# A change to a kernel

A Trainium2 kernel in raw Bass. Each change is traced through the code before it is run; then its result is given, and at the end why.

## The kernel

This version passes the check below. Parts that the changes do not touch are left out, as marked.

~~~python
from contextlib import ExitStack
import numpy as np
import concourse.bass as bass
from concourse import mybir
F32 = mybir.dt.float32
BF16 = mybir.dt.bfloat16
I32 = mybir.dt.int32
ALU = mybir.AluOpType
ACT = mybir.ActivationFunctionType
AX = mybir.AxisListType
NB = 16
T = 128
D = 256
TOK = NB * T
# ... lines 15 to 18 left out
        self.eng, self.fn, self.waits, self.signals, self.value, self.end = eng, fn, waits, False, 0, 0
# ... lines 20 to 30 left out
class Prog:
# ... lines 32 to 39 left out
        self.free, self.step = dict.fromkeys(self.ENGS, 0), 0
    def add(self, eng, fn, waits, cost=200):
        ws = list(flat(waits)) + self.pending[eng]
        self.pending[eng] = []
        for w in ws:
            if isinstance(w, Op):
                w.signals = True
        op = Op(eng, fn, ws)
        self.q[eng].append(op)
        op.end = self.free[eng] = cost + max(
            [self.free[eng]] + [self.LATENCY[w.eng] + w.end for w in ws
                                if isinstance(w, Op) and (w.eng, eng) != ("tensor", "tensor")])
        self.step = max(self.step, op.end)
        return op
# ... lines 54 to 56 left out
    def dma(self, group, out, in_, *waits, eng="sync"):
        group.n += 16
        sem = group.sem
        self.add(eng, lambda e: e.dma_start(out, in_).then_inc(sem, 16), waits).dma = True
        return group
    def stage_end(self):
        last = [self.q[e][-1] for e in ("tensor", "scalar", "vector", "gpsimd") if self.q[e]]
# ... lines 64 to 69 left out
    def mm(self, out, lhsT, rhs, start, stop, *waits, **kw):
        cost = self.per(rhs, 0.42 if rhs.dtype == BF16 else 1.68, 4)
        return self.add("tensor", lambda e: e.matmul(out, lhsT, rhs, start=start, stop=stop, **kw), waits, cost)
    def tr(self, out, in_, ident, *waits):
        return self.add("tensor", lambda e: e.transpose(out, in_, ident), waits, 161)
    def act(self, out, in_, func, *waits, **kw):
        return self.add("scalar", lambda e: e.activation(out, in_, func, **kw), waits, self.per(out, 0.75, 150))
    def elementwise(self, eng, fn, out, waits):
        return self.add(eng, fn, waits, self.per(out, {"vector": 1.05, "scalar": 0.75, "gpsimd": 2.3}[eng]))
    def tt(self, eng, out, a, b, op, *waits):
        return self.elementwise(eng, lambda e: e.tensor_tensor(out, a, b, op), out, waits)
    def ts(self, eng, out, in_, s1, s2, op0, op1, *waits):
        if s2 is None:
            return self.elementwise(eng, lambda e: e.tensor_scalar(out, in_, s1, None, op0), out, waits)
        return self.elementwise(eng, lambda e: e.tensor_scalar(out, in_, s1, s2, op0, op1), out, waits)
# ... lines 85 to 87 left out
    def cp(self, eng, out, in_, *waits):
        if eng == "scalar":
            return self.elementwise(eng, lambda e: e.copy(out, in_), out, waits)
        return self.elementwise(eng, lambda e: e.tensor_copy(out, in_), out, waits)
    def red(self, out, in_, op, *waits, **kw):
        return self.elementwise("vector", lambda e: e.tensor_reduce(out, in_, AX.X, op, **kw), in_, waits)
# ... lines 94 to 133 left out
    def done(self, n, *ops):
        self.readers[n] = list(flat(ops))
        self.open[n] = False
def interleave(k, units, width, apart=0):
    units, live, slots = list(units)[::-1], [], list(range(width))
    start = k.free["tensor"]
    while units or live:
        while units and slots:
            live.append([start, units.pop()(slots[0]), slots.pop(0)])
            start += apart
        u = min(live, key=lambda u: u[0])
        k.step = 0
        op = next(u[1], live)
        if op is live:
            live.remove(u)
            slots.append(u[2])
            continue
        u[0] = op.end if op else k.step or 1 + max(v[0] for v in live)
def split3(k, hi, mid, lo, x, r, tmp, *waits):
    o = k.cp("vector", hi, x, *waits)
# ... lines 154 to 158 left out
class Core:
    BASE = 16512
    def __init__(self, nc, ctx, ins):
        self.nc, self.ins = nc, ins
        k = self.k = Prog(nc, ctx)
        self.names, self.rb, self.used = 0, None, {}
        self.low = self.BASE
        self.X = self.at("X", [128, NB, D], F32)
        self.xT = self.at("xT", [128, 2, TOK], F32)
        self.ident = self.at("ident", [128, 128], F32)
# ... lines 169 to 173 left out
        self.R = self.at("R", [128, 4, D], F32)
        self.st = self.at("st", [128, 4, 12], F32)
# ... lines 176 to 178 left out
        self.ps = ctx.enter_context(nc.psum_tensor("ps", [128, 8, 512], F32))
# ... lines 180 to 195 left out
    def at(self, name, shape, dt, off=None):
        size = int(np.prod(shape[1:])) * (2 if dt == BF16 else 4)
        size = -(-size // 32) * 32
        if off is None:
            off = self.low
            self.low += size
        self.names += 1
        assert off + size <= 229360, (name, off + size)
        return self.nc.alloc_sbuf_tensor_at(f"{name}_{self.names}", list(shape), dt, offset=off)
# ... lines 205 to 207 left out
        self.rb = Ring(list(ids))
        self.rb.readers = [self.used.get(b, []) for b in self.rb.bufs]
    def bank(self):
        n, b, free = self.rb.take()
        return n, self.ps[:, b, :], free
    def accumulate(self, tag, total, lhs, w, *waits):
        n = self.count.get(tag, 0)
        self.count[tag] = n + 1
        for j in range(4):
            t = self.k.mm(self.ps[:, j // 2, 256 * (j % 2):256 * (j % 2) + 256], lhs(j), w,
                          n == 0 and j % 2 == 0, n == total - 1 and j % 2 == 1, *waits,
                          self.accfree if n == 0 else None, skip_group_check=True)
        return t, n == total - 1
# ... lines 221 to 226 left out
        n, p, free = self.bank()
# ... lines 228 to 234 left out
    def rsqrt(self, x, eps, w, *waits, scale=None):
        k = self.k
        y, v, a = w
        if scale is None:
            o = k.ts("vector", v, x, eps, None, ALU.add, None, *waits)
        else:
            o = k.ts("vector", v, x, scale, eps, ALU.mult, ALU.add, *waits)
        o = k.ts("vector", y.bitcast(I32), v.bitcast(I32), 1, None, ALU.logical_shift_right, None, o)
        o = k.ts("vector", y.bitcast(I32), y.bitcast(I32), -1.0, 1597463007.0, ALU.mult, ALU.add, o)
        for _ in range(3):
            o = k.stt(a, y, -0.5, y, ALU.mult, ALU.mult, o)
            o = k.tt("vector", a, a, v, ALU.mult, o)
            o = k.stt(y, a, 1.5, y, ALU.add, ALU.mult, o)
        return o
    def finish(self, g, residual, last=False):
        k = self.k
        R, st, w = self.R, self.st, self.rsq
# ... lines 252 to 269 left out
def bc(ap, n, inner=False):
    if inner:
        return ap.unsqueeze(2).broadcast_to([ap.shape[0], ap.shape[1], n])
    return ap.unsqueeze(1).broadcast_to([ap.shape[0], n, ap.shape[1]])
def g4(ap):
    return ap.rearrange("p (b t) -> p b t", b=4)
def conv(k, acc, p, w, bias, free, *waits):
    o = k.act(acc, p, ACT.Identity, free, *waits, scale=w[:, 3:4], bias=bias)
# ... lines 278 to 283 left out
    k, ins = c.k, c.ins
# ... lines 285 to 310 left out
    one = c.at("done", [64, 128], F32)
# ... lines 312 to 316 left out
        F = lambda name, *shape: c.at(f"d{name}{i}", [128, *shape], F32)
# ... lines 318 to 325 left out
    F = lambda name: [b[name] for b in bufs]
    KQ, acc, V, E = F("KQ"), F("acc"), F("V"), F("E")
    NT, RT, Tm, TT, Z = F("NT"), F("RT"), F("T"), F("TT"), F("Z")
    O, G, st, sw = F("O"), F("G"), F("st"), F("sw")
# ... lines 330 to 340 left out
        cols = slice(512 * g, 512 * g + 512)
        n, p, free = c.bank()
# ... lines 343 to 368 left out
    end = [pre] * SLOTS
    def unit(s, g, h):
        cols = slice(512 * g, 512 * g + 512)
# ... lines 372 to 384 left out
        bn, p, free = c.bank()
# ... lines 386 to 392 left out
        bn, p, t = project(3)
# ... lines 394 to 405 left out
        bn, p, t = project(2)
# ... lines 407 to 411 left out
        bn, p, free = c.bank()
# ... lines 413 to 434 left out
        bn, p, free = c.bank()
# ... lines 436 to 464 left out
        bn, p, free = c.bank()
# ... lines 466 to 471 left out
        bn, p, free = c.bank()
# ... lines 473 to 489 left out
        bn, p, free = c.bank()
# ... lines 491 to 497 left out
        end[s], last = c.accumulate(g, 16, lambda j: G[s][:, 128 * j:128 * j + 128], w["wo"][:, h, :], o, w["l2"])
# ... lines 499 to 503 left out
    interleave(c.k, (lambda s, g=g, h=h: unit(s, g, h) for g in range(4) for h in range(16)), SLOTS, APART)
# ... lines 505 to 510 left out
def project_cols(c, out, w, g, free, *waits):
    k = c.k
    for j in range(2):
        o = k.mm(out, w[:, j, :], c.xT[:, j, 512 * g:512 * g + 512], j == 0, j == 1, free,
                 c.xtready[4 * g:4 * g + 4], *waits)
    return o
def transpose4(c, eng, out, src, o, *waits):
    k = c.k
    bn, p, free = c.bank()
    for j in range(4):
        t = k.tr(p[:, 128 * j:128 * j + 128], src(j), c.ident[:, :], o, free)
    e = k.cp(eng, out, p, t, *waits)
    c.rb.done(bn, e)
    return e
def load_self(c):
    k, ins = c.k, c.ins
# ... lines 527 to 533 left out
def self_attention(c, w):
    k = c.k
    SL = 2
    QK = [c.at("aQK", [128, 2, 2, 512], F32) for _ in range(SL)]
    V = [c.at("aV", [128, 4, D], F32) for _ in range(SL)]
    S = [c.at("aS", [128, 4, T], F32) for _ in range(SL)]
    P = [c.at("aP", [128, 4, T], F32) for _ in range(SL)]
    PT = [c.at("aPT", [128, 512], F32) for _ in range(SL)]
    m = [c.at("am", [128, 12], F32) for _ in range(SL)]
    c.banks(range(8))
    end = [None] * SL
    def unit(s, g):
        st = end[s]
# ... lines 547 to 561 left out
        bn, p, free = c.bank()
# ... lines 563 to 574 left out
        pt = transpose4(c, "scalar", PT[s][:, :], lambda j: P[s][:, j, :], e, st)
# ... lines 576 to 588 left out
        for bn, _ in held:
            c.rb.done(bn, f)
        end[s] = [f, t]
    interleave(c.k, (lambda s, g=g: unit(s, g) for g in range(4)), SL)
def load_spline(c):
    k, ins = c.k, c.ins
# ... lines 595 to 601 left out
def spline(c, w):
# ... lines 603 to 605 left out
    XN, W, PR = (c.at(n, [128, 4, D], F32) for n in ("sXN", "sW", "sPR"))
# ... lines 607 to 611 left out
    cs, oc = (c.at(n, [128, 4, 8], F32) for n in ("scs", "soc"))
    m = c.at("sm", [128, 32], F32)
    st, sw = c.at("sst", [128, 4, 8], F32), c.at("ssw", [128, 12], F32)
    c.banks(range(8))
    V = "vector"
# ... lines 617 to 647 left out
        o2 = k.tt(V, PR[:, :, :].rearrange("p b (t j) -> p (b t) j", j=4),
                  XN[:, :, :].rearrange("p b (t j) -> p (b t) j", j=4),
                  bc(oh[:, bs, :].rearrange("p b t -> p (b t)"), 4, True), ALU.mult, o)
        o2 = k.red(xs[:, bs, :], PR[:, :, :].rearrange("p b (t j) -> p b j t", j=4), ALU.add, o2)
# ... lines 652 to 659 left out
    bn, p, free = c.bank()
# ... lines 661 to 675 left out
        bn, p, free = c.bank()
# ... lines 677 to 694 left out
        o1 = k.tt(V, v4(u), xs[:, bs, :], bc(mn, 4, True), ALU.subtract, gt)
# ... lines 696 to 712 left out
        def residual(b, R, free, o=o):
# ... lines 714 to 719 left out
def finish2(c, g, held, ready, release=True):
    f = c.finish(g, lambda b, R, free: c.k.tt("vector", R, rows2(c, held, g, b), c.X[:, b, :], ALU.add, ready, free))
    for bn, _ in held:
        c.rb.done(bn, f)
    return f
def transpose_rows(c, out, src, o, *waits):
# ... lines 726 to 728 left out
        bn, p, free = c.bank()
# ... lines 730 to 738 left out
    k, ins = c.k, c.ins
# ... lines 740 to 748 left out
def retention(c, w):
    k = c.k
    V_ = "vector"
    SL = 2
    F = lambda n, *s: [c.at("r" + n, [128, *s], F32) for _ in range(SL)]
    QE, KT, M1, M2 = F("QE", 2, 2, 512), F("KT", 2, 512), F("M1", 512), F("M2", 512)
    V, G, Rt = F("V", 4, D), F("G", 4, D), F("Rt", 16, T)
    Cn, Sq, GT = F("Cn", 4, D), F("Sq", 4, D), F("GT", 2, 512)
    m, sw = F("m", 128), F("sw", 192)
    c.banks(range(8))
    end = [None] * SL
    def unit(s, g):
        st = end[s]
        for n in range(2):
            for i in range(2):
                b1, p1, free = c.bank()
# ... lines 765 to 768 left out
                b2, p2, free = c.bank()
                t = project_cols(c, p2, w["w"][:, 2 * n + 1, :, 128 * i:128 * i + 128], g, free)
                a2 = k.tt(V_, g4(M2[s][:, :]), g4(p2), bc(w["xp"][:, 2 * n + 1, :], 4), ALU.mult, t)
# ... lines 772 to 792 left out
        for j in range(4):
# ... lines 794 to 805 left out
            for h in range(16):
                hs = slice(16 * h, 16 * h + 16)
# ... lines 808 to 836 left out
        end[s] = [finish2(c, g, held, t), t]
    interleave(c.k, (lambda s, g=g: unit(s, g) for g in range(4)), SL)
def qdq(c, x, s, waits, quant=None):
    k = c.k
    n = x.shape[1]
    V = "vector"
    am, sc, rc = s[:, 0:n], s[:, n:2 * n], s[:, 2 * n:3 * n]
    o = k.red(am, x, ALU.max, waits, apply_absolute_value=True)
    o = k.ts(V, sc, am, float(np.float32(1.0) / np.float32(127.0)), 1e-8, ALU.mult, ALU.max, o)
    o = k.add(V, lambda e: e.reciprocal(rc, sc), [o])
    last = None
    for j in range(n):
        q = k.ts(V, x[:, j, :], x[:, j, :], rc[:, j:j + 1], MAGIC, ALU.mult, ALU.add, o)
        last = q
    q = k.ts(V, x, x, MAGIC, 127.0, ALU.subtract, ALU.min, last)
    for j in range(n):
        last = k.ts(V, x[:, j, :], x[:, j, :], -127.0, sc[:, j:j + 1], ALU.max, ALU.mult, q)
    return last
def load_cross(c):
    k, ins = c.k, c.ins
# ... lines 857 to 868 left out
def cross_attention(c, w):
    k = c.k
    V_ = "vector"
    SL = 2
    F = lambda n, *s: [c.at("x" + n, [128, *s], F32) for _ in range(SL)]
# ... lines 874 to 876 left out
    QT, XT, KE, V = F("QT", 2, 512), F("XT", 2, 512), F("KE", 2, 2, 512), F("V", 4, D)
    XQ, P, PT, O = F("XQ", 4, D), F("P", 16, T), F("PT", 16 * T), F("O", 4, D)
# ... lines 879 to 886 left out
    end = [None] * SL
    def unit(s, g):
        st = end[s]
# ... lines 890 to 901 left out
        for i in range(2):
# ... lines 903 to 905 left out
            for r in range(2):
                ke = k.act(KE[s][:, i, r, :], p, ACT.Identity, t, st, b0, scale=w["par"][:, r:r + 1],
                           bias=bk[:, 2 * i + r:2 * i + r + 1])
# ... lines 909 to 920 left out
        pt = y = None
        for j in range(4):
            ts = slice(128 * j, 128 * j + 128)
            for r in range(4):
# ... lines 925 to 931 left out
                for h in range(4):
                    hh = 8 * (h // 2) + 2 * r + h % 2
                    n = 16 * j + hh
                    ex = k.act(P[s][:, hh, :], p[:, 128 * h:128 * h + 128], ACT.Exp, o, st, y, pt,
                               bias=mx[s][:, 0, n:n + 1], accum_out=mx[s][:, 1, n:n + 1])
                c.rb.done(bn, ex)
                yield
            hs = slice(16 * j, 16 * j + 16)
            r = k.add(V_, lambda e, hs=hs: e.reciprocal(mx[s][:, 2, hs], mx[s][:, 1, hs]), [ex, st])
            for q4 in range(4):
                pt = transpose4(c, V_ if q4 % 2 else "scalar", PT[s][:, 512 * q4:512 * q4 + 512],
# ... lines 943 to 968 left out
        end[s] = [finish2(c, g, held, t), t, y]
    interleave(c.k, (lambda s, g=g: unit(s, g) for g in range(4)), SL)
def load_gated(c):
    k, ins = c.k, c.ins
# ... lines 973 to 982 left out
def gated(c, w):
    k = c.k
    V_ = "vector"
    SL = 2
    G = [c.at("fG", [128, 512], F32) for _ in range(2)]
    H = [c.at("fH", [128, 6, 512], F32) for _ in range(SL)]
# ... lines 989 to 991 left out
    bsd = bc(w["sd"][:, :], 5)
    wd = k.ts("gpsimd", w["dn"][:, 0:5, :], w["dni"][:, 0:5, :], 128.0, None, ALU.subtract, None, w["l"])
    wd2 = k.ts("gpsimd", w["dn"][0:64, 5, :], w["dni"][0:64, 5, :], 128.0, None, ALU.subtract, None, w["l"])
    wd = k.tt("gpsimd", w["dn"][:, 0:5, :], w["dn"][:, 0:5, :], bsd, ALU.mult, wd, w["l"])
    wd = k.tt("gpsimd", w["dn"][0:64, 5, :], w["dn"][0:64, 5, :], w["sd"][0:64, :], ALU.mult, wd2)
    end = [None] * SL
    gfree = Ring(range(2))
    def unit(s, g):
        for n in range(6):
            M = 128 if n < 5 else 64
            cs = slice(128 * n, 128 * n + M)
            bn, p, free = c.bank()
            t = project_cols(c, p[0:M, :], w["gu"][:, 0, :, cs], g, free, wg)
            gi, _, gf = gfree.take()
            a = k.act(G[gi][0:M, :], p[0:M, :], ACT.Silu, t, gf, scale=w["s"][0:M, n:n + 1])
            c.rb.done(bn, a)
            bn, p, free = c.bank()
            t = project_cols(c, p[0:M, :], w["gu"][:, 1, :, cs], g, free)
            h = k.stt(H[s][0:M, n, :], p[0:M, :], w["s"][0:M, 6 + n:7 + n], G[gi][0:M, :], ALU.mult, ALU.mult,
                      t, a, end[s])
            c.rb.done(bn, h)
            gfree.done(gi, h)
            yield
        held = []
        for hh in range(2):
            bn, p, free = c.bank()
            for j in range(2):
                b = 2 * hh + j
                for n in range(6):
                    M = 128 if n < 5 else 64
                    t = k.mm(p[:, 256 * j:256 * j + 256], H[s][0:M, n, 128 * b:128 * b + 128], w["dn"][0:M, n, :],
                             n == 0, n == 5, h, wd, free)
            held.append((bn, p))
            yield
        end[s] = t
        finish2(c, g, held, t)
    interleave(c.k, (lambda s, g=g: unit(s, g) for g in range(4)), SL)
# ... lines 1029 to 1067 stand in the diff
            for j in range(2):
                t = project_rows(c, p[:, 256 * j:256 * j + 256], w["dn"][:, :, 0:256], 4 * g + 2 * h + j, 256, free, w["l"])
            pp.append((bn, p))
            for j in range(2):
# ... lines 1072 to 1174 stand in the diff
         "rp": c.at("hrp", [128, 2, 128], F32), "gm": c.at("hgm", [128, 1], F32), "l": k.loads()}
    k.dma(w["l"], w["par"][:, :], ins["c_par"])
    k.dma(w["l"], w["rp"][:, :, :], ins["c_rowpar"])
    k.dma(w["l"], w["gm"][:, :], ins["h_gamma"])
    k.dma(w["l"], w["ctx"][:, :, :], ins["ctx_2048"].rearrange("b t d -> t b d"))
    return w
def channels(c, w, gamma=False, last=False):
    k = c.k
    V_ = "vector"
    SL = 2
    F = lambda n, *s: [c.at("h" + n, [128, *s], F32) for _ in range(SL)]
    KE, VE, P, PT, m = F("KE", 2, D), F("VE", 2, 2, 128), F("P", 2, 8, D), F("PT", 2, 8, D), F("m", 3, 16)
    par4 = c.at("hpar4", [128, 2], F32)
    p4 = k.ts(V_, par4[:, :], w["par"][:, :], 0.25, None, ALU.mult, None, w["l"])
    c.banks(range(8))
    end = [None] * SL
    def unit(s, g):
        held = []
        for j in range(4):
            b = 4 * g + j
            st = end[s]
            for e in range(2):
                ke = k.act(KE[s][:, e, :], w["ctx"][:, b, :], ACT.Copy, w["l"], p4, st, scale=par4[:, e:e + 1])
            bn, p, free = c.bank()
            for nt in range(2):
                t = k.tr(p[:, 128 * nt:128 * nt + 128], w["ctx"][:, b, 128 * nt:128 * nt + 128], c.ident[:, :],
                         free, w["l"], c.c_ok)
            for e in range(2):
                ve = k.tt(V_, VE[s][:, :, e, :], p[:, 0:256].rearrange("p (n c) -> p n c", n=2), bc(w["rp"][:, e, :], 2),
# ... lines 1204 to 1206 left out
            for r in range(4):
                rs = slice(32 * r, 32 * r + 32)
                for mt in range(2):
                    bn, p, free = c.bank()
                    t = k.mm(p, c.X[rs, b, 128 * mt:128 * mt + 128], KE[s][rs, :, :].rearrange("p e n -> p (e n)"),
                             True, True, ke, free, c.xready[b])
                    i0 = 8 * mt + 2 * r
                    o = k.red(m[s][:, 0, i0:i0 + 2], p.rearrange("p (e n) -> p e n", e=2), ALU.max, t, st, negate=True)
                    for e in range(2):
                        ex = k.act(P[s][:, mt, 2 * r + e, :], p[:, 256 * e:256 * e + 256], ACT.Exp, o, st,
                                   bias=m[s][:, 0, i0 + e:i0 + e + 1], accum_out=m[s][:, 1, i0 + e:i0 + e + 1])
# ... lines 1218 to 1226 left out
                for nt in range(2):
# ... lines 1228 to 1232 left out
                    pt = k.cp("scalar" if nt else V_, PT[s][:, nt, 2 * r:2 * r + 2, :],
# ... lines 1234 to 1255 left out
    interleave(c.k, (lambda s, g=g: unit(s, g) for g in range(4)), SL)
# ... lines 1257 to 1259 left out
    k, ins = c.k, c.ins
# ... lines 1261 to 1266 left out
def ternary(c, w):
    k = c.k
    V_ = "vector"
    SL = 2
    F = lambda n, *s: [c.at("t" + n, [128, *s], F32) for _ in range(SL)]
    XN, st_, sw, m = F("XN", 4, D), F("st", 4, 8), F("sw", 12), F("m", 12)
    QB = [c.at("tQB", [128, 4, D], BF16) for _ in range(SL)]
    QT = [c.at("tQT", [128, 2, 512], BF16) for _ in range(SL)]
    G, PM, PT = F("G", 512), F("PM", 1024), F("PT", 8, 128)
# ... lines 1276 to 1279 left out
    end = [None] * SL
    def unit(s, g):
        st = end[s]
# ... lines 1283 to 1302 left out
        bn, p, free = c.bank()
# ... lines 1304 to 1312 left out
        pt = None
        for b in range(4):
            ts = slice(128 * b, 128 * b + 128)
            for h in range(2):
                hs = slice(512 * h, 512 * h + 512)
# ... lines 1318 to 1329 left out
            for h in range(2):
                pt = transpose4(c, V_ if h else "scalar", PT[s][:, 4 * h:4 * h + 4, :].rearrange("p n t -> p (n t)"),
# ... lines 1332 to 1343 left out
        end[s] = t
        finish2(c, g, held, t)
    interleave(c.k, (lambda s, g=g: unit(s, g) for g in range(4)), SL)
def load_quant(c):
    k, ins = c.k, c.ins
# ... lines 1349 to 1356 left out
def quant(c, w):
    k = c.k
    V_ = "vector"
    SL = 2
    F = lambda n, *s: [c.at("q" + n, [128, *s], F32) for _ in range(SL)]
# ... lines 1362 to 1369 left out
    for n, name in enumerate(("w1", "w2")):
        o = k.red(g1[:, n:n + 1], flat2[name], ALU.max, w["l"], apply_absolute_value=True)
        bn, p, free = c.bank()
# ... lines 1373 to 1375 left out
        bn, p, free = c.bank()
# ... lines 1377 to 1381 left out
        gs = k.ts(V_, g1[:, 8 + n:9 + n], g1[:, 4 + n:5 + n], 1.0 / 16129.0, None, ALU.mult, None, o)
# ... lines 1383 to 1385 left out
    end = [None] * SL
    def rowscale(am, sc, dq, n, o):
        o1 = k.add(V_, lambda e: e.reciprocal(sc, am), [o])
        o1 = k.ts(V_, sc, sc, 127.0, None, ALU.mult, None, o1)
        return o1, k.ts(V_, dq, am, g1[:, 8 + n:9 + n], None, ALU.mult, None, o1)
    def unit(s, g):
        st = end[s]
# ... lines 1393 to 1400 left out
        bn, p, free = c.bank()
# ... lines 1402 to 1410 left out
        for b in range(4):
            ts = slice(128 * b, 128 * b + 128)
            for h in range(2):
                hs = slice(512 * h, 512 * h + 512)
# ... lines 1415 to 1441 left out
        end[s] = t
# ... lines 1443 to 1446 left out
        for bn, _ in held:
            c.rb.done(bn, f)
    interleave(c.k, (lambda s, g=g: unit(s, g) for g in range(4)), SL)
def load_scan(c):
    k, ins = c.k, c.ins
# ... lines 1452 to 1463 left out
def scan(c, w):
    k = c.k
    V_ = "vector"
    SL = 4
    cb, dd, nw = (lambda i: w["s"][:, i:i + 1]), (lambda i: w["s"][:, 34 + i:35 + i]), (lambda i: w["s"][:, 66 + i:67 + i])
    hm = c.at("mhm", [128, TOK], BF16)
    lo = c.at("mlo", [64, TOK], BF16)
# ... lines 1471 to 1473 left out
    one = c.at("mone", [64, 128], F32)
    BC = c.at("mBC", [128, 2, 512], F32)
    CB = [c.at("mCB", [128, 4, T], F32) for _ in range(2)]
    SQ = [c.at("mSQ", [128, 512], F32) for _ in range(2)]
    sw = c.at("msw", [128, 16], F32)
    F = lambda n, *s: [c.at("m" + n, [128, *s], F32) for _ in range(SL)]
    acc, tn, Z = F("acc", 512), F("tn", 512), F("Z", 512)
    eoff = [c.low + 4096 * i for i in range(SL)]
    E = F("E", 2, 512)
    half = [c.at("mhalf", [64, 512], BF16, eoff[i] + 2048) for i in range(SL)]
    o = k.act(ah[:, 0:1], w["h"][:, 1:2], ACT.Exp, w["l"])
    a_ok = k.ts(V_, ah[:, 1:2], ah[:, 0:1], -1.0, None, ALU.mult, None, o)
# ... lines 1486 to 1492 left out
    end = [None] * SL
    dec, pre, sums, used, squared = {}, {}, {}, {g: [] for g in range(4)}, {}
    def steps(s, g):
        st = end[s]
        x, e, u, d, q = acc[s][0:64, :], tn[s][0:64, :], Z[s][0:64, :], E[s][0:64, 0, :], E[s][0:64, 1, :]
        gs = slice(512 * g, 512 * g + 512)
        bn, p, free = c.bank()
        t = project_cols(c, p[0:64, :], w["in"][:, :, 8448:8512], g, free, w["l"])
        o = k.ts(V_, x, p[0:64, :], w["h"][:, 0:1], None, ALU.add, None, t, st, w["l"])
        c.rb.done(bn, o)
        yield
        a = k.act(e, x, ACT.Abs, o, st)
        a = k.act(e, e, ACT.Exp, a, scale=-1.0)
        yield
        o = k.ts(V_, x, x, 0.0, None, ALU.max, None, a)
        o1 = k.ts(V_, u, e, 1.0, None, ALU.add, None, a, st)
        o2 = k.ts(V_, d, u, 1.0, None, ALU.subtract, None, o1, st)
        l = k.act(u, u, ACT.Ln, o2)
        o3 = k.ts(V_, q, d, 0.0, None, ALU.is_equal, None, o2, st)
        o3 = k.tt(V_, q, q, e, ALU.mult, o3)
        o2 = k.stt(d, d, 0.0, d, ALU.is_equal, ALU.add, o3)
        yield
        o2 = k.add(V_, lambda en: en.reciprocal(d, d), [o2], 3300)
        o2 = k.tt(V_, d, d, e, ALU.mult, o2)
        yield
        o2 = k.tt(V_, d, d, u, ALU.mult, o2, l)
        o2 = k.tt(V_, d, d, q, ALU.add, o2)
        dt = k.tt(V_, x, x, d, ALU.add, o2, o)
        o = k.ts(V_, e, x, ah[:, 1:2], None, ALU.mult, None, dt, a_ok)
        yield
        for j in range(4):
            b = 4 * g + j
            js = slice(128 * j, 128 * j + 128)
            sc = k.add(V_, lambda en, js=js: en.tensor_tensor_scan(
                u[:, js], one[:, :], e[:, js], 0.0, ALU.mult, ALU.add), [o, m1])
            bn, p, free = c.bank()
            t = k.tr(p[:, 0:64], u[:, js], c.ident[0:64, 0:64], sc, free)
            t = k.tr(p[:, 64:128], x[:, js], c.ident[0:64, 0:64], dt)
            c1 = k.ts(V_, col[:, b, 0, :], p[:, 0:64], -1.0, None, ALU.mult, None, t)
            c2 = k.ts(V_, col[:, b, 1, :], p[:, 64:128], 0.5, None, ALU.mult, None, t)
            c.rb.done(bn, c2)
            yield
        sp = split3(k, hm[0:64, gs], hm[64:128, gs], lo[:, gs], u, d, half[s][:, :], sc)
        dec[g] = [sp, c1, c2]
        end[s] = [sp, c2, t]
    def silu_conv(i, g, s, out, st):
        bn, p, free = c.bank()
# ... lines 1540 to 1547 left out
    def shared(s, g):
        st = [end[s], pre.get(g - 1)]
        o = yield from silu_conv(32, g, s, BC[:, 0, :], st)
        yield
        o2 = yield from silu_conv(33, g, s, BC[:, 1, :], [st, o])
        yield
        bn, p, free = c.bank()
        for j in range(4):
            js = slice(128 * j, 128 * j + 128)
            t = k.mm(p[:, js], BC[:, 0, js], BC[:, 1, js], True, True, o, o2, free)
        old = used[g - 2] if g > 1 else None
        q = k.stt(CB[g % 2][:, :, :], g4(p), 0.25, bc(c.tril[:, :], 4), ALU.mult, ALU.mult, t, old, c.c_ok)
        c.rb.done(bn, q)
        squared[g] = k.set("gpsimd", SQ[g % 2][:, :], 0.0, sums.get(g - 2))
        pre[g] = [q, t]
        end[s] = [o2, q, t]
    def unit(s, g, i):
        while g not in pre:
            yield
        st = end[s]
        bn, p, free = c.bank()
# ... lines 1569 to 1576 left out
        while g not in dec:
            yield
        M = []
        for e_ in range(2):
            h = 2 * i + e_
            gs = slice(512 * g, 512 * g + 512)
# ... lines 1583 to 1585 left out
            t = k.mm(g4(p), c.identb[:, :], bc(c.neg[:, :], 4), False, True)
            yield t
            for j in range(4):
                ex = k.act(E[s][:, e_, 128 * j:128 * j + 128], p[:, 128 * j:128 * j + 128], ACT.Exp, t, st,
                           bias=col[:, 4 * g + j, 0, h:h + 1])
            c.rb.done(bn, ex)
            yield t
            M.append(k.tt(V_ if e_ else "gpsimd", g4(E[s][:, e_, :]), g4(E[s][:, e_, :]), CB[g % 2][:, :, :],
                          ALU.mult, ex, pre[g]))
            yield x
        used[g] = used[g][-2 * SL:] + M
        bn, p, free = c.bank()
        for j in range(4):
            t = k.tr(p[:, 128 * j:128 * j + 128], acc[s][:, 128 * j:128 * j + 128], c.ident[:, :], x, free)
# ... lines 1600 to 1605 left out
        bn, p, free = c.bank()
# ... lines 1607 to 1612 left out
        c.rb.done(bn, y)
        y = k.stt(acc[s][:, :], acc[s][:, :], 0.5, Z[s][:, :], ALU.mult, ALU.mult, y, z)
        a = k.act(tn[s][:, :], acc[s][:, :], ACT.Square, y)
        squared[g] = k.tt("gpsimd", SQ[g % 2][:, :], SQ[g % 2][:, :], tn[s][:, :], ALU.add, a, squared[g])
        yield y
        t, last = c.accumulate(g, 32, lambda j: acc[s][:, 128 * j:128 * j + 128], w["wo"][:, i, :], y, wo_ok)
        end[s] = [t, squared[g]]
        if last:
            yield
            bn, p, free = c.bank()
            for j in range(4):
                sums[g] = k.mm(p[:, j:j + 1], SQ[g % 2][:, 128 * j:128 * j + 128], c.ones[:, 0:1], True, True, squared[g], free)
            r = c.rsqrt(p[:, 0:4], 1e-5, [sw[:, 4 * n:4 * n + 4] for n in range(3)], sums[g], scale=1.0 / 4096)
            c.rb.done(bn, r)
# ... lines 1627 to 1636 stand in the diff
    with ExitStack() as ctx:
        c = Core(nc, ctx, ins)
        k = c.k
        todo = STAGES if stages is None else [STAGES[i] for i in stages]
        for n, (load, run) in enumerate(todo):
            c.low = c.free0
            w = load(c)
            run(c, w)
            k.stage_end()
        lo = k.loads()
        for b in range(NB):
            k.dma(lo, out[b], c.X[:, b, :], c.xready[b])
        k.add("sync", lambda e: e.nop(), [lo])
        k.emit()
STAGES = [(load_delta, delta), (load_self, self_attention), (load_spline, spline),
# ... lines 1652 to 1654 left out
def _constants():
# ... lines 1656 to 1658 left out
    lv = np.zeros((128, 8, 128), np.float32)
    for n in range(7):
        z = 1 << n
        m = (t == s) * 1.0 - ((s // (2 * z) == t // (2 * z)) & ((s // z) % 2 == 1) & ((t // z) % 2 == 0))
        lv[:, n, :] = m.T if n == 0 else m
    d = 16
    xs = (np.arange(0, d, 2, dtype=np.float32) + np.float32(0.4 * d)) / np.float32(1.4 * d)
    pos = np.arange(128, dtype=np.float32)
    scale = xs[None, :] ** (pos[:, None] / np.float32(64))
    ang = pos[:, None] * (np.float32(1.0) / np.float32(10000.0) ** (np.arange(8, dtype=np.float32) / np.float32(8)))[None, :]
    sgn = np.tile(np.array([-1, 1], np.float32), 64)[:, None]
    tab = lambda m: np.tile(np.repeat(m, 2, 1).T, (8, 1)).astype(np.float32)
    sn, cs = np.sin(ang).astype(np.float32), np.cos(ang).astype(np.float32)
    inv = np.float32(1.0) / scale
    xpos = np.stack([tab(cs * scale), sgn * tab(sn * scale), tab(cs * inv), sgn * tab(sn * inv)], 1)
    gam = np.float32(1.0) - np.exp(np.linspace(np.log(1.0 / 32), np.log(1.0 / 64), 16, dtype=np.float32)).astype(np.float32)
    dec = np.where(t >= s, gam[:, None, None] ** np.maximum(t - s, 0).astype(np.float32)[None], np.float32(0))
    par = (i // 16 % 2)[:, None] == np.arange(2)[None, :]
    inv = np.float32(1.0) / np.float32(500000.0) ** (np.arange(0, 64, 2, dtype=np.float32) / np.float32(64))
    an = pos[:, None] * inv[None, :]
    tab2 = lambda m: np.tile(np.repeat(m, 2, 1).T, (2, 1))
    rope = np.stack([tab2(np.cos(an)), sgn * tab2(np.sin(an))], 1)
    return {
# ... lines 1682 to 1687 left out
        "c_neg": np.where(s > t, np.float32(-1e30), np.float32(0)).astype(np.float32),
        "c_tril": (s <= t).astype(np.float32),
        "c_levels": lv,
        "c_iota": np.broadcast_to(np.concatenate([np.arange(8), np.arange(64), np.arange(16), np.zeros(8)]).astype(np.float32),
                                  (128, 96)),
    }
def _layout(a):
    import numpy as np
    f = lambda n: np.asarray(a[n])
    L = {}
    cols = lambda v: v.reshape(-1, 128).T
    rows = lambda v: np.broadcast_to(v[None, :], (128, v.shape[0]))
    z16 = np.zeros((256, 16), np.float32)
    L["d_ab"] = np.concatenate([f("L0_attn_Wa"), z16, f("L0_attn_Wb"), z16], 1)
    zb = np.zeros(16, np.float32)
    L["d_abb"] = np.concatenate([f("L0_attn_ba"), zb, f("L0_attn_bb"), zb])[:, None]
    cw = [f(f"L0_attn_{n}conv_w").reshape(16, 128, 4).transpose(1, 0, 2).reshape(128, 64) for n in "qkv"]
    cb = [f(f"L0_attn_{n}conv_b").reshape(16, 128).T for n in "qkv"]
    L["d_small"] = np.concatenate(cw + cb + [f("L0_attn_ln_g")[:, None], f("L0_attn_ln_b")[:, None],
                                             np.zeros((128, 32), np.float32)], 1)
    L["a_w"] = np.stack([f(f"L0_xattn_W{n}").T for n in "qkv"])
    L["a_b"] = np.concatenate([cols(f("L0_xattn_bq")), cols(f("L0_xattn_bk"))], 1)
    L["a_bv"] = rows(f("L0_xattn_bv"))
    L["s_gb"] = np.stack([rows(f("L0_ffn_ln_gamma")), rows(f("L0_ffn_ln_beta"))], 1)
    L["s_sl"] = rows(f("L0_ffn_spline_slopes").reshape(-1)).reshape(128, 256, 16)
    L["s_tab"] = np.concatenate([f("L0_ffn_spline_bases").reshape(64, 64), f("L0_ffn_spline_slopes").reshape(64, 64),
                                 f("L0_ffn_output_scale")[:, None]], 1)
    nat = lambda n: f(f"L1_attn_W_{n}").transpose(1, 0, 2).reshape(256, 256)
    swap = lambda m: m.reshape(256, 128, 2)[:, :, ::-1].reshape(256, 256)
    L["r_w"] = np.stack([nat("Q"), swap(nat("Q")), nat("K"), swap(nat("K")), nat("V"), f("L1_attn_W_G"), f("L1_attn_W_O")])
    L["r_gn"] = np.stack([rows(f("L1_attn_gn_weight")), rows(f("L1_attn_gn_bias"))], 1)
    L["x_wkv"] = f("L1_xattn_wkv").T
    L["x_b"] = np.concatenate([cols(f("L1_xattn_bq")), cols(f("L1_xattn_bkv")[:256])], 1)
    L["x_bv"] = rows(f("L1_xattn_bkv")[256:])
    L["x_bp"] = f("L1_xattn_bp")[None, :]
    L["f_gate"], L["f_up"], L["f_down"] = (f(f"L1_ffn_wq_{n}").T for n in ("gate", "up", "down"))
    z64 = np.zeros(64, np.float32)
    L["f_s"] = np.concatenate([cols(np.concatenate([f(f"L1_ffn_s_{n}"), z64])) for n in ("gate", "up")], 1)
    L["f_sd"] = rows(f("L1_ffn_s_down"))
    wkd = f("L2_attn_w_kv_down").T
    kr = wkd[:, 64:]
# ... lines 1729 to 1739 stand in the diff
    L["t_dn"] = f("L2_ffn_W_d").T
    L["q_w1"], L["q_w2"] = f("L3_ffn_W1").T, f("L3_ffn_W2").T
    L["q_b1"], L["q_b2"] = rows(f("L3_ffn_B1")), rows(f("L3_ffn_B2"))
    L["m_in"], L["m_wo"] = f("L3_attn_W_in").T, f("L3_attn_W_out").T
    L["m_cw"] = f("L3_attn_conv_w").reshape(34, 128, 4).transpose(1, 0, 2)
    L["m_s"] = np.concatenate([cols(f("L3_attn_conv_b")), cols(np.repeat(f("L3_attn_D_param"), 64)),
                               cols(f("L3_attn_norm_w"))], 1)
    L["m_h"] = np.stack([f("L3_attn_dt_bias"), f("L3_attn_A_log")], 1)
    return L
_DIRECT = ["x", "L0_attn_Wq", "L0_attn_Wk", "L0_attn_Wv", "L0_attn_Wg", "L0_attn_Wo", "mask_BxSxS2_ff0", "L1_xattn_wq", "L1_xattn_wp", "ctx_2048"]
def kernel(**inputs):
    import numpy as _np
    import concourse.bacc as _bacc
    from concourse import mybir as _mybir
    from concourse.bass_utils import run_bass_kernel_spmd as _run
# ... lines 1755 to 1758 left out
    arrays, ins = {}, {}
# ... lines 1760 to 1762 left out
        ins[name] = nc.dram_tensor(f"in_{name}", a.shape, _mybir.dt.from_np(a.dtype), kind="ExternalInput").ap()
    out = nc.dram_tensor("out_0", (16, 128, 256), _mybir.dt.float32, kind="ExternalOutput").ap()
# ... lines 1765 to 1767 left out
~~~

## The check

Each version is built for the chip and then run in the instruction-level simulator with its race detector on. The run must end, and the outputs must be finite and agree with the reference within bounds. A version can fail by a data race, a semaphore race, a deadlock, NaN or inf, wrong values, a read of memory that it has not written, or a refusal by the build. The simulator fills memory that was never written with NaN and refuses most reads of bytes that still belong to an earlier tile. The race detector takes semaphore waits and drains, with what follows from them, as order. Queue order serves between TensorE's matmuls and transposes, except in the row-tile case below; on another engine it does not order a compute instruction's write after an earlier compute instruction's read, whatever the distance. It also counts as data races, when nothing orders them, two engines on one PSUM bank and 32-partition quadrant, reads included; two matmuls from different row tiles of one tiling mode into one bank and quadrant; and two Pool instructions in which different Q7 cores both read or both write the same 16 partitions, the cores being counted from each operand's start partition. A wait on an engine's compute instruction covers its earlier compute instructions. Most reads of SBUF or PSUM bytes last written under another tensor's name are refused, padding included.

## Change 1, to the kernel above

~~~diff
--- before.py
+++ after.py
@@ -1029,39 +1029,59 @@
 def load_latent(c):
     k, ins = c.k, c.ins
     w = {"dn": c.at("ldn", [128, 2, 512], F32), "nw": c.at("lnw", [128, 3], F32),
-         "qu": c.at("lqu", [128, 2, 4096], F32), "ku": c.at("lku", [64, 4096], F32),
+         "q": c.at("lq", [128, 2, 16, 128], F32), "sw": c.at("lsw", [128, 2, 1024], F32),
+         "qT": c.at("lqT", [128, 16, 192], F32), "kvT": c.at("lkvT", [128, 16, 2, 64], F32),
          "wo": c.at("lwo", [128, 16, D], F32), "cs": c.at("lcs", [128, 2, T], F32), "l": k.loads(), "l2": k.loads()}
     k.dma(w["l"], w["dn"][:, :, :], ins["l_dn"].rearrange("(c p) n -> p c n", p=128))
     k.dma(w["l"], w["nw"][:, :], ins["l_nw"])
     k.dma(w["l"], w["cs"][:, :, :], ins["c_rope"])
-    k.dma(w["l2"], w["qu"][:, 0, :], ins["l_qu"][0:128, :])
-    k.dma(w["l2"], w["qu"][0:64, 1, :], ins["l_qu"][128:192, :])
-    k.dma(w["l2"], w["ku"][:, :], ins["l_ku"])
+    k.dma(w["l2"], w["qT"][:, :, :], ins["l_qT"])
+    k.dma(w["l2"], w["kvT"][:, :, :, :], ins["l_kvT"])
+    for name in ("q", "sw"):
+        src = ins["l_" + name]
+        dst = w[name][:, :, :, :].rearrange("p c h n -> p c (h n)") if name == "q" else w[name][:, :, :]
+        k.dma(w["l2"], dst[:, 0, :], src[0:128, :])
+        k.dma(w["l2"], dst[0:64, 1, :], src[128:192, :])
     k.dma(w["l2"], w["wo"][:, :, :], ins["l_wo"].rearrange("(h p) n -> p h n", p=128))
     return w
 def latent(c, w):
     k = c.k
     V_ = "vector"
-    SL = 2
+    SL = 4
     SC = 192.0 ** -0.5
+    B = c.at("lB", [128, 8, D], F32)
+    G2 = lambda n, *s: [c.at("l" + n, [128, *s], F32) for _ in range(2)]
+    CN, CQ, KK, RA, RB = G2("CN", 4, 320), G2("CQ", 2, 512), G2("KK", 2, 512), G2("RA", 512), G2("RB", 512)
+    sg, sn = G2("sg", 8), G2("sn", 24)
     F = lambda n, *s: [c.at("l" + n, [128, *s], F32) for _ in range(SL)]
-    CN, CQ, CK, KR = F("CN", 4, 256), F("CQ", 2, 512), F("CK", 512), F("KR", 512)
-    sg, sw = F("sg", 8), F("sw", 24)
-    QR, M2 = F("QR", 512), F("M2", 512)
-    QN, KN, V, P, PT, OT, m = F("QN", 512), F("KN", 512), F("V", 512), F("P", 4, T), F("PT", 512), F("OT", 512), F("m", 16)
+    QA, M2, P, PT, m = F("QA", 2, 512), F("M2", 512), F("P", 2, 4, T), F("PT", 2, 512), F("m", 2, 16)
+    OT = M2
     c.accumulators()
+    for n in range(2):
+        for i, rows in ((0, 128), (1, 64)):
+            bn, p, free = c.bank()
+            for h in range(8):
+                t = k.mm(p[0:rows, 64 * h:64 * h + 64], w["qT"][:, 8 * n + h, 128 * i:128 * i + rows],
+                         w["kvT"][:, 8 * n + h, 0, :], True, True, w["l2"], free)
+            a_ok = k.cp("scalar", w["q"][0:rows, i, 8 * n:8 * n + 8, :].rearrange("p (q e) n -> p q (e n)", e=2)[:, :, 64:192],
+                        p[0:rows, :].rearrange("p (q n) -> p q n", n=128), t)
+            c.rb.done(bn, a_ok)
+    for n in range(4):
+        bn, p, free = c.bank()
+        for q in range(2):
+            for e in range(2):
+                h = 4 * n + 2 * q + e
+                t = k.mm(p[64 * e:64 * e + 64, 256 * q:256 * q + 256], w["kvT"][:, h, 1, :], w["wo"][:, h, :], True, True,
+                         w["l2"], free)
+        b_ok = k.act(B[:, 2 * n:2 * n + 2, :], p.rearrange("p (q n) -> p q n", q=2), ACT.Copy, t, w["l"],
+                     scale=w["nw"][:, 2:3])
+        c.rb.done(bn, b_ok)
     end = [None] * SL
-    gend = {}
-    ready = {}
-    def rope(p1, p2, t1, t2, b1, b2, out, tmp, *waits):
-        a1 = k.tt(V_, g4(out), g4(p1), bc(w["cs"][:, 0, :], 4), ALU.mult, t1, waits)
-        a2 = k.tt(V_, g4(tmp), g4(p2), bc(w["cs"][:, 1, :], 4), ALU.mult, t2, waits)
-        c.rb.done(b1, a1)
-        c.rb.done(b2, a2)
-        return k.tt("gpsimd", out, out, tmp, ALU.add, a1, a2)
-    def prelude(g):
-        s = g % SL
-        st = gend.get(g - 2)
+    used, ready = {g: [] for g in range(4)}, {}
+    def shared(s, g):
+        while g > 1 and len(used[g - 2]) < 8:
+            yield
+        s, st = g % 2, used[g - 2] if g > 1 else None
         pp = []
         for h in range(2):
             bn, p, free = c.bank()
@@ -1072,103 +1092,115 @@
                 b = 2 * h + j
                 k.act(CN[s][:, b, 0:192], p[:, 256 * j:256 * j + 192], ACT.Square, t, st, accum_out=sg[s][:, b:b + 1])
                 o = k.act(CN[s][:, b, 192:256], p[:, 256 * j + 192:256 * j + 256], ACT.Square, accum_out=sg[s][:, 4 + b:5 + b])
+        yield
         o1 = k.ts(V_, sg[s][:, 0:4], sg[s][:, 0:4], 1.0 / 192, None, ALU.mult, None, o)
         o1 = k.ts(V_, sg[s][:, 4:8], sg[s][:, 4:8], 1.0 / 64, None, ALU.mult, None, o1)
-        o1 = c.rsqrt(sg[s][:, 0:8], 1e-6, [sw[s][:, 8 * i:8 * i + 8] for i in range(3)], o1, st)
+        o1 = c.rsqrt(sg[s][:, 0:8], 1e-6, [sn[s][:, 8 * i:8 * i + 8] for i in range(3)], o1, st)
         for h in range(2):
             bn, p = pp[h]
             for j in range(2):
                 b = 2 * h + j
-                k.ts(V_, CN[s][:, b, 0:192], p[:, 256 * j:256 * j + 192], sw[s][:, b:b + 1], None, ALU.mult, None, o1, o)
-                o2 = k.ts(V_, CN[s][:, b, 192:256], p[:, 256 * j + 192:256 * j + 256], sw[s][:, 4 + b:5 + b], None,
-                          ALU.mult, None)
+                k.ts(V_, CN[s][:, b, 0:192], p[:, 256 * j:256 * j + 192], sn[s][:, b:b + 1], None, ALU.mult, None, o1, o)
+                for r in (192, 256):
+                    o2 = k.ts(V_, CN[s][:, b, r:r + 64], p[:, 256 * j + 192:256 * j + 256], sn[s][:, 4 + b:5 + b], None,
+                              ALU.mult, None, st)
             c.rb.done(bn, o2)
         yield
-        for i, (lo, n, out) in enumerate(((0, 128, CQ[s][:, 0, :]), (128, 64, CQ[s][0:64, 1, :]), (192, 64, CK[s][0:64, :]))):
+        for i, (lo, n) in enumerate(((0, 128), (128, 64), (192, 128))):
             bn, p, free = c.bank()
             for j in range(4):
                 t = k.tr(p[0:n, 128 * j:128 * j + 128], CN[s][:, j, lo:lo + n], c.ident[:, :], o2, free)
-            e = k.act(out, p[0:n, :], ACT.Copy, t, st, w["l"], scale=w["nw"][0:n, i:i + 1])
+            if i < 2:
+                e = k.act(CQ[s][0:n, i, :], p[0:n, :], ACT.Copy, t, st, w["l"], scale=w["nw"][0:n, i:i + 1])
+            else:
+                k.act(KK[s][64:128, 0, :], p[64:128, :], ACT.Copy, t, st, w["l"], scale=w["nw"][64:128, 2:3])
+                e = k.act(KK[s][0:64, 1, :], p[0:64, :], ACT.Copy, t, st, w["l"], scale=w["nw"][0:64, 2:3])
             c.rb.done(bn, e)
-        yield
-        b1, p1, f1 = c.bank()
-        t1 = project_cols(c, p1, w["dn"][:, :, 256:384], g, f1)
-        b2, p2, f2 = c.bank()
-        t2 = project_cols(c, p2, w["dn"][:, :, 384:512], g, f2)
-        kr = rope(p1, p2, t1, t2, b1, b2, KR[s][:, :], M2[s][:, :], st, w["l"], end[0], end[1])
-        ready[g] = [e, kr]
-        yield
-    def up(p, M0, g, free, *waits):
-        s = g % SL
-        k.mm(p, w["qu"][:, 0, M0:M0 + 128], CQ[s][:, 0, :], True, False, free, *waits)
-        return k.mm(p, w["qu"][0:64, 1, M0:M0 + 128], CQ[s][0:64, 1, :], False, True)
+            yield
+        a = []
+        for n, out in ((0, RA), (1, RB)):
+            bn, p, free = c.bank()
+            t = project_cols(c, p, w["dn"][:, :, 256 + 128 * n:384 + 128 * n], g, free)
+            a.append(k.tt(V_, g4(out[s][:, :]), g4(p), bc(w["cs"][:, n, :], 4), ALU.mult, t, st, w["l"]))
+            c.rb.done(bn, a[-1])
+            yield
+        r0 = k.tt(V_, KK[s][0:64, 0, :], RA[s][0:64, :], RB[s][0:64, :], ALU.add, a, st)
+        r1 = k.tt(V_, KK[s][64:128, 1, :], RA[s][64:128, :], RB[s][64:128, :], ALU.add, a, st)
+        ready[g] = [e, r0, r1]
+    def up(p, w0, w1, s, free, *waits):
+        k.mm(p, w0, CQ[s][:, 0, :], True, False, free, *waits)
+        return k.mm(p, w1, CQ[s][0:64, 1, :], False, True)
     def unit(s, g, pr):
-        gs = g % SL
-        if pr == 0:
-            yield from prelude(g)
         while g not in ready:
             yield
-        st = end[s]
-        rd = ready[g]
-        b1, p1, f1 = c.bank()
-        t1 = up(p1, 2048 + 128 * pr, g, f1, rd, w["l2"])
-        b2, p2, f2 = c.bank()
-        t2 = up(p2, 3072 + 128 * pr, g, f2)
-        qr = rope(p1, p2, t1, t2, b1, b2, QR[s][:, :], M2[s][:, :], st, rd)
-        yield
+        st, gs, rd = end[s], g % 2, ready[g]
+        bn, p, free = c.bank()
+        ps = slice(128 * pr, 128 * pr + 128)
+        t = up(p, w["sw"][:, 0, ps], w["sw"][0:64, 1, ps], gs, free, rd, w["l2"])
+        yield t
+        m2 = k.tt(V_, g4(M2[s][:, :]), g4(p), bc(w["cs"][:, 1, :], 4), ALU.mult, t, st, w["l"])
+        c.rb.done(bn, m2)
+        qa = []
         for e in range(2):
             h = 2 * pr + e
-            hs = slice(64 * e, 64 * e + 64)
-            bn, p, free = c.bank()
-            t = up(p, 128 * h, g, free)
-            qn = k.cp("scalar", QN[s][:, :], p, t, st)
-            c.rb.done(bn, qn)
-            bn, p, free = c.bank()
-            t = k.mm(p, w["ku"][:, 128 * h:128 * h + 128], CK[gs][0:64, :], True, True, free)
-            kn = k.cp("scalar", KN[s][:, :], p, t, st)
-            c.rb.done(bn, kn)
-            yield
-            bn, p, free = c.bank()
-            for j in range(4):
-                ts = slice(128 * j, 128 * j + 128)
-                t = k.mm(p[:, ts], CK[gs][0:64, ts], w["ku"][:, 2048 + 128 * h:2048 + 128 * h + 128], True, True, free)
-            v = k.cp(V_, V[s][:, :], p, t, st)
-            c.rb.done(bn, v)
-            yield
+            bn, p, free = c.bank()
+            t = up(p, w["q"][:, 0, h, :], w["q"][0:64, 1, h, :], gs, free, a_ok)
+            yield t
+            rot, lat = slice(64 * e, 64 * e + 64), slice(64 - 64 * e, 128 - 64 * e)
+            a = k.tt(V_, g4(QA[s][rot, e, :]), g4(p[rot, :]), bc(w["cs"][rot, 0, :], 4), ALU.mult, t, st)
+            a2 = k.cp("scalar", QA[s][lat, e, :], p[lat, :], t, st, a)
+            c.rb.done(bn, a, a2)
+            a = k.tt(V_, QA[s][rot, e, :], QA[s][rot, e, :], M2[s][rot, :], ALU.add, a, m2)
+            qa.append([a, a2])
+            yield t
+        pts = []
+        for e in range(2):
             bn, p, free = c.bank()
             k.mm(g4(p), c.neg[:, :], bc(c.identb[:, :], 4), True, False, free, skip_group_check=True)
             for j in range(4):
                 ts = slice(128 * j, 128 * j + 128)
-                k.mm(p[:, ts], QN[s][:, ts], KN[s][:, ts], False, False, qn, kn, skip_group_check=True)
-                t = k.mm(p[:, ts], QR[s][hs, ts], KR[gs][hs, ts], False, j == 3, qr, rd, skip_group_check=True)
-            o = k.red(m[s][:, 0:4], g4(p), ALU.max, t, st, negate=True)
-            o = k.ts(V_, m[s][:, 0:4], m[s][:, 0:4], SC, None, ALU.mult, None, o)
+                t = k.mm(p[:, ts], QA[s][:, e, ts], KK[gs][:, e, ts], False, j == 3, qa[e], skip_group_check=True)
+            yield t
+            me = m[s][:, e, :]
+            o = k.red(me[:, 0:4], g4(p), ALU.max, t, st, negate=True)
+            o = k.ts(V_, me[:, 0:4], me[:, 0:4], SC, None, ALU.mult, None, o)
             for j in range(4):
-                ex = k.act(P[s][:, j, :], p[:, 128 * j:128 * j + 128], ACT.Exp, o, st, scale=SC, bias=m[s][:, j:j + 1],
-                           accum_out=m[s][:, 4 + j:5 + j])
+                ex = k.act(P[s][:, e, j, :], p[:, 128 * j:128 * j + 128], ACT.Exp, o, st, scale=SC, bias=me[:, j:j + 1],
+                           accum_out=me[:, 4 + j:5 + j])
             c.rb.done(bn, ex)
             yield
-            r = k.add(V_, lambda x: x.reciprocal(m[s][:, 8:12], m[s][:, 4:8]), [ex])
+            r = k.add(V_, lambda x, me=me: x.reciprocal(me[:, 8:12], me[:, 4:8]), [ex])
+            pn = k.tt("gpsimd", P[s][:, e, :, :], P[s][:, e, :, :], bc(me[:, 8:12], 128, True), ALU.mult, r)
+            yield
+            bn, p, free = c.bank()
             for j in range(4):
-                pn = k.ts("gpsimd", P[s][:, j, :], P[s][:, j, :], m[s][:, 8 + j:9 + j], 1.0, ALU.mult, ALU.mult, r)
-            yield
-            pt = transpose4(c, V_, PT[s][:, :], lambda j: P[s][:, j, :], pn, st)
-            yield
-            bn, p, free = c.bank()
+                t = k.tr(p[:, 128 * j:128 * j + 128], P[s][:, e, j, :], c.ident[:, :], pn, free)
+            yield t
+            pts.append(k.cp(V_, PT[s][:, e, :], p, t, st))
+            c.rb.done(bn, pts[e])
+            yield t
+        yield
+        bn, p, free = c.bank()
+        for e in range(2):
             for j in range(4):
                 ts = slice(128 * j, 128 * j + 128)
-                t = k.mm(p[:, ts], V[s][:, ts], PT[s][:, ts], True, True, v, pt, free)
-            ot = k.cp("scalar", OT[s][:, :], p, t, st)
-            c.rb.done(bn, ot)
-            yield
-            st, last = c.accumulate(g, 16, lambda j: OT[s][:, 128 * j:128 * j + 128], w["wo"][:, h, :], ot)
-        end[s] = st
-        gend.setdefault(g, []).append(st)
+                t = k.mm(p[64 * e:64 * e + 64, ts], CN[gs][:, j, 192:256], PT[s][:, e, ts], True, True, pts[e], free)
+        yield t
+        ot = k.cp("scalar", OT[s][:, :], p, t, st, qa)
+        c.rb.done(bn, ot)
+        yield
+        t, last = c.accumulate(g, 8, lambda j: OT[s][:, 128 * j:128 * j + 128], B[:, pr, :], ot, b_ok)
+        end[s] = t
+        used[g].append(t)
         if last:
             yield
             c.accfree = c.finish(g, lambda b, R, free: k.tt(
-                V_, R, c.ps[:, b % 4 // 2, 256 * (b % 2):256 * (b % 2) + 256], c.X[:, b, :], ALU.add, st, free))
-    interleave(c.k, (lambda s, g=g, pr=pr: unit(s, g, pr) for g in range(4) for pr in range(8)), SL)
+                V_, R, c.ps[:, b % 4 // 2, 256 * (b % 2):256 * (b % 2) + 256], c.X[:, b, :], ALU.add, t, free))
+    units = []
+    for g in range(4):
+        units.insert(len(units) - (4 if g else 0), lambda s, g=g: shared(s, g))
+        units += [lambda s, g=g, pr=pr: unit(s, g, pr) for pr in range(8)]
+    interleave(k, units, SL)
 def load_channels(c):
     k, ins = c.k, c.ins
     w = {"ctx": c.at("hctx", [128, NB, D], F32), "par": c.at("hpar", [128, 2], F32),
@@ -1627,10 +1659,9 @@
             c.accfree = c.finish(g, lambda b, R, free: k.stt(
                 R, c.ps[:, b % 4 // 2, 256 * (b % 2):256 * (b % 2) + 256], sw[:, b % 4:b % 4 + 1], c.X[:, b, :],
                 ALU.mult, ALU.add, t, r, free))
-    units = []
+    units = [lambda s, g=g: steps(s, g) for g in range(4)]
     for g in range(4):
-        at = len(units) - (6 if g else 0)
-        units[at:at] = [lambda s, g=g: steps(s, g), lambda s, g=g: shared(s, g)]
+        units.insert(len(units) - (4 if g else 0), lambda s, g=g: shared(s, g))
         units += [lambda s, g=g, i=i: unit(s, g, i) for i in range(32)]
     interleave(k, units, SL)
 def program(nc, ins, out, stages=None):
@@ -1729,11 +1760,15 @@
     sw2 = lambda m: m.reshape(m.shape[0], -1, 2)[:, :, ::-1].reshape(m.shape)
     L["l_dn"] = np.concatenate([f("L2_attn_w_q_down").T, wkd[:, :64], kr, kr, sw2(kr), sw2(kr)], 1)
     qn = np.concatenate([f("L2_attn_q_norm_w"), z64])
-    L["l_nw"] = np.concatenate([cols(qn), np.concatenate([f("L2_attn_kv_norm_w"), z64])[:, None]], 1)
-    qu = f("L2_attn_w_q_up").T.reshape(192, 16, 192)
-    qr = qu[:, :, 128:].reshape(192, 1024)
-    L["l_qu"] = np.concatenate([qu[:, :, :128].reshape(192, 2048), qr, sw2(qr)], 1)
-    L["l_ku"] = f("L2_attn_w_kv_up").T.reshape(64, 16, 2, 128).transpose(0, 2, 1, 3).reshape(64, 4096)
+    L["l_nw"] = np.concatenate([cols(qn), np.tile(f("L2_attn_kv_norm_w"), 2)[:, None]], 1)
+    qu = f("L2_attn_w_q_up").reshape(16, 192, 192)
+    L["l_qT"] = qu[:, :128, :].transpose(1, 0, 2)
+    qr = qu[:, 128:, :].transpose(2, 0, 1)
+    L["l_sw"] = sw2(qr.reshape(192, 1024))
+    qa = np.zeros((192, 16, 128), np.float32)
+    qa[:, 0::2, :64], qa[:, 1::2, 64:] = qr[:, 0::2], qr[:, 1::2]
+    L["l_q"] = qa.reshape(192, 2048)
+    L["l_kvT"] = f("L2_attn_w_kv_up").reshape(16, 2, 128, 64).transpose(2, 0, 1, 3)
     L["l_wo"] = f("L2_attn_w_o").T
     L["h_gamma"] = np.broadcast_to(f("L3_xattn_gamma").reshape(1, 1), (128, 1))
     L["t_gu"] = np.stack([f("L2_ffn_W_g").T, f("L2_ffn_W_u").T])
~~~

### Trace

1. Hunks in order.
- `load_latent`: `qu` and `ku` go; `q`, `sw`, `qT`, `kvT` come, under `w["l2"]`.
- `latent` head: SL 2 to 4. `B` is new, CN/CQ/KK/RA/RB/sg/sn have two copies, and QA/M2/P/PT/m have four. `OT = M2`. Two prologue loops fill `w["q"]` and `B`.
- `shared`: replaces `prelude`, indexed g % 2, gated by `used[g-2]`.
- `unit`: absorbed queries, 128-row scores, latent-valued output, 8 accumulations per group.
- `units`: shared is inserted 4 before the end.
- `scan`: all four `steps` first, shared 4 before the end.
- `_layout`: `l_nw`, `l_qT`, `l_sw`, `l_q`, `l_kvT`.

2. Does it fit? Weights: 4096+32+16384+8192+12288+8192+16384+1024 = 66592. B is 8192. Two-copy set: (5120+4096+4096+2048+2048+32+96)·2 = 35072. Four-copy set: (4096+2048+4096+4096+128)·4 = 57856. Sum 167712. The printed core is 16512+16384+16384+512+4096+192 = 54080, giving 221792 of 229360 and leaving 7568 for the core lines left out. In scan the printed uses of `w["in"]` reach column 8512 in two halves (68096 bytes if fp32 and fully resident). With `wo` at 32768 and the rest near 71 KB it needs about 226 KB by the same base, so the unseen core part appears to be at most about 3 KB. Latent then fits.

3. Prologue one. n=0, i=0: eight matmuls, lhsT `qT[:, h, 0:128]`, rhs `kvT[:, h, 0, :]`, contract the 128 nope dims and give [q rank, latent] at columns 64h. Each start flag clears bits of the bank, not data, so earlier columns survive. For i=1, rows = 64 and the slice is 128:192. The copy's target `(q e) n -> p q (e n)` at 64:192 is columns 64..127 of even heads, then 0..63 of odd heads; the source groups heads 2q and 2q+1 likewise. Host `qa` puts rope at 0:64 of even and 64:128 of odd heads. The halves are complementary. Is the copy ordered after the DMA that fills the same rows? It waits `t`, and t waits `w["l2"]`, which includes `q`.

4. Prologue two. n=1, q=0, e=1 gives h=5, output partitions 64..127, columns 0..255; B index 2n+q = 2 = h//2. The e=0 and e=1 outputs lie in different quadrants, so start flags do not interact; q=1's start clears bits over data already complete. Both have K=128, so no row tiles differ. Scale `nw[:, 2:3]` is the kv norm weight tiled twice, so row 64e+c gets weight c. That matches V being taken from unweighted CN.

5. Shared, g=0. Squares by ScalarE fill CN[:, b, 0:256] and sg. VectorE waits `o` (the last one), then rsqrt into sn[0:8], then overwrites CN and writes the duplicate at 256:320. All 320 columns get written before transposes at (0,128), (128,64), (192,128), which wait `o2`. The third transpose yields the latent on partitions 0..63 and 64..127; KK[64:128, 0] and KK[0:64, 1] take them at matching partitions. RA/RB sums fill KK[0:64, 0] and KK[64:128, 1]. `ready` holds e, r0, r1. Every half of KK has a writer.

6. Shared, g=2 reuses copy 0. The loop `len(used[g - 2]) < 8` holds it until eight accumulate ops of group 0 exist, and `st` is that list. Those ops follow, on TensorE, every read of CN, CQ, KK. Scalar squares wait st, KK writes wait st, RA/RB writes wait st. The old VectorE reads of RA by r0/r1 are covered too, because group 0's units waited `rd`. sn goes through rsqrt with st; sg is written after the first act, which waits st.

7. Unit, first trip. `up` with sw: K=128 then K=64 from row 0, start then stop. M2 rows 64e..64e+63 hold head e's swapped rope times sine. For e=0: rot 0:64, lat 64:128; for e=1: rot 64:128, lat 0:64; both agree with step 3. VectorE reads p[rot], ScalarE reads p[lat] and waits `a`, so the bank is not shared in time. The bank is released by both ops. The rope add waits a and m2. Each tensor_tensor has one PSUM input at most, and its two SBUF inputs start at the same partition.

8. Scores: neg with start, then per j a full 128-row matmul of QA and KK, start False, accumulating on bits set over all 512 columns. The same term sum as before: rope dot plus latent dot. Exp writes P[:, e, j], sums into me[4+j]; the reciprocal lambda binds `me=me`; the GpSimd product touches only SBUF and waits r. The transposes wait pn.

9. Output matmul: lhsT CN[:, j, 192:256] [keys, 64], rhs PT; output at partition 64e. `ot` reads all 128 rows after t. Does OT = M2 race? ot waits `qa`, which holds the final VectorE adds, the only M2 readers. The next unit's m2 write waits `end[s]`, the accumulate that read OT. Same object, so the tensor-name rule is satisfied.

10. Slot reuse of P, PT, QA, m: the writers wait st. That accumulate waited ot, a ScalarE op after all exps; its TensorE predecessors waited pn and pts. GpSimd's read of me[8:12] is ordered through pn, the transposes and st, then red, exp, r. Covered.

11. Can group 1's first accumulate be emitted before group 0's `finish` sets `c.accfree`? Order: sh0, u0..u3, sh1, u4..u7, then u(1,0). Units have nearly equal step sequences on monotonic `free` clocks, so a later one is unlikely to gain a whole unit on an earlier one. Taking a unit as length 1 and shared as x, u7 starts around x and u(1,0) around 1, a gap of 1-x. Tensor work near 9 µs for shared against 12 µs per unit with four lanes puts x well below 1; later groups give the same gap. The window needed is one accumulate, a few µs. It looks safe, though only the exact clock settles it.

12. Bank ring: three units hold one each across yields and shared holds two, five of what appear to be six outside the accumulators. `Ring.take` is left out, so its behaviour with open banks cannot be checked.

13. Slot waits: if sh2 had to spin, the three other lanes could still finish group 0; every shared precedes its consumers. No cycle.

14. Scan: four steps occupy four distinct slots; `dec[g]` is set for all. Shared g starts after unit 27 of g-1, when `used[g-2]` and `sums[g-2]` are complete; `pre.get(g-1)` exists, so BC reuse stays ordered. hm, lo, col are indexed by g. The boundary to the next group again leaves a gap of most of a unit.

15. Layout: qT[d, h, r], kvT[d, h, which, c] follow from reshaping the untransposed weights. `qr` is [192, 16, 64], and sw2 swaps pairs over 1024 columns. Consistent with the old tables.

16. Forecast: a pass. The riskiest new access is OT over M2, closed by `ot = k.cp("scalar", OT[s][:, :], p, t, st, qa)`. What remains is the accumulator hand-over of step 11 and the unseen ring of step 12.

Verdict before the run: it passes the check (chance of passing: 80 in 100).

### Result

The version passed the check.

## Why change 1 passed

A near version failed with a data race:

~~~text
RaceCondition: Serialization hazard (Pool instruction with Q7 core 0 reading SBUF partitions 64-79 then Pool instruction with Q7 core 4 reading SBUF partitions 64-79): the earlier instruction is Pool instruction #287 and engine Pool is only synchronized with Pool instructions through #282 when the current instruction issues; two Q7 cores both reading, or both writing, the same 16 SBUF partitions at the same time can corrupt data and hang the Pool engine (seen on trn2 hardware). Make the Pool engine wait for the earlier instruction's completion before it issues the current one.
Earlier instruction:
[cut]
~~~

From that version to this one:

~~~diff
--- before.py
+++ after.py
@@ -1125,6 +1125,6 @@
             c.rb.done(bn, a[-1])
             yield
-        r0 = k.tt("gpsimd", KK[s][0:64, 0, :], RA[s][0:64, :], RB[s][0:64, :], ALU.add, a, st)
-        r1 = k.tt("gpsimd", KK[s][64:128, 1, :], RA[s][64:128, :], RB[s][64:128, :], ALU.add, a, st)
+        r0 = k.tt(V_, KK[s][0:64, 0, :], RA[s][0:64, :], RB[s][0:64, :], ALU.add, a, st)
+        r1 = k.tt(V_, KK[s][64:128, 1, :], RA[s][64:128, :], RB[s][64:128, :], ALU.add, a, st)
         ready[g] = [e, r0, r1]
     def up(p, w0, w1, s, free, *waits):
@@ -1151,5 +1151,5 @@
             a2 = k.cp("scalar", QA[s][lat, e, :], p[lat, :], t, st, a)
             c.rb.done(bn, a, a2)
-            a = k.tt("gpsimd", QA[s][rot, e, :], QA[s][rot, e, :], M2[s][rot, :], ALU.add, a, m2)
+            a = k.tt(V_, QA[s][rot, e, :], QA[s][rot, e, :], M2[s][rot, :], ALU.add, a, m2)
             qa.append([a, a2])
             yield t
~~~

The change could most easily have broken on the Pool queue. Its four-lane pipeline processes half tiles, and the second half starts at partition 64. The rule comes from the check and the message: Q7 cores are counted from each operand's start partition, and two Pool instructions in which different cores read the same 16 partitions need a wait between them.

In the near version, `r1` reads `RA[s][64:128, :]` on `"gpsimd"`, and the rotary add with e=1 reads `QA[s][rot, e, :]` there from partition 64. Core 0 then reads partitions 64-79. `pn`, a 128-partition Pool product starting at 0, reads 64-79 with core 4. The message has core 0 first in #287, with Pool synchronized only through #282. The later instruction is likely `pn`, since `r0` and the e=0 add span only 64 partitions from 0. Which half-tile add is #287 is not named.

Waits on the operands do not help, because another lane's `pn` depends on that lane's own `r`.

The passing version writes `r0 = k.tt(V_, ...)`, `r1 = k.tt(V_, ...)` and `a = k.tt(V_, QA[s][rot, e, :], ...)`. The only Pool instruction left in the printed lines of `latent` is `pn`, always starting at partition 0, so in it core k always serves the same partitions. Most of the body of `finish`, which `latent` calls, is left out. VectorE has no Q7 cores.

On a chip. No chip run of this version is shown, and a pass in the simulator leaves that open.

The trace in hindsight. The forecast was right. Steps 7 to 10 carry most of it: the halves match, and `qa` orders OT over M2. The deciding risk was missed. Step 8 says only that the GpSimd product "touches only SBUF and waits r", and step 7 checks start partitions for VectorE inputs, but no step compares the start partitions of Pool operands across lanes. Recounted, 66592 + 8192 + 35072 + 57856 = 167712, and 54080 more gives 221792. Step 2's core remainder, step 11's clock estimate and step 12's ring rested on left-out lines or guesses, as does step 14's gap at the group boundary. The pass settles space, the accumulator hand-over and the ring for this build in the simulator.

To carry over. When a change splits work into half tiles starting at partition 64, list every Pool instruction in the stage, count its Q7 cores from each operand's start partition, and require a Pool wait or an explicit drain wherever different cores both read or both write the same 16 partitions, other lanes included.
